# A change to a kernel

A Trainium2 kernel in raw Bass. Each change is traced through the code before it is run; then its result is given, and at the end why.

## The inputs

From the reference program:

~~~python
kernel_name = 'mk_gnn_preln_d1_gnn_r8_527e5a'
~~~

The reference program's inputs, by name, type and shape:

~~~text
x: float32 [12500, 32]
src: int32 [212500]
dst: int32 [212500]
edge_attr_16: float32 [212500, 16]
L0_gnn_W_bond: float32 [16, 1024]
L0_gnn_b_bond: float32 [1024]
L0_gnn_W_ih: float32 [96, 32]
L0_gnn_W_hh: float32 [96, 32]
L0_gnn_b_ih: float32 [96]
L0_gnn_b_hh: float32 [96]
~~~

## The kernel

This version passes the check below. Parts that the changes do not touch are left out, as marked.

~~~python
import concourse.bass as bass
from concourse import mybir
from contextlib import ExitStack
F32 = mybir.dt.float32
BF16 = mybir.dt.bfloat16
I32 = mybir.dt.int32
U32 = mybir.dt.uint32
ALU = mybir.AluOpType
ACT = mybir.ActivationFunctionType
AX = mybir.AxisListType
P = 128
D = 32
K = 16
REC = K + 2
STREAMS = 5
RSLOTS = 3
CT = 4
CB = 4
WB = 2
TRING = 8
STEPS = 4
EPS = 1e-5
def sizes(n_nodes, n_edges):
    blocks = -(-n_nodes // P)
    rounds = -(-n_edges // (P * STREAMS))
    rounds = -(-rounds // RSLOTS) * RSLOTS
    tiles = (n_edges + P * blocks) // P
    tiles = -(-tiles // (CT * CB)) * CT * CB
    return blocks, -(-blocks // 20) * 20, rounds, tiles
def gnn_kernel(nc, x, src, dst, bond, w_cat, b_cat, w_ih, w_hh, b_ih, b_hh, out, n_edges):
    n_nodes = x.shape[0]
    cols = src.shape[1]
    BLK, NBLK, ROUNDS, NT = sizes(n_nodes, n_edges)
    assert cols == STREAMS * ROUNDS
    NCH = NT // CT
    ITERS = NCH // CB
    HC = NBLK * D
    GW = 10 * D
    GROUPS = HC // GW
    full = n_nodes // P
    rest = n_nodes - full * P
    EVT = 2 * CT + NT + CT
    W1 = STREAMS * BLK
    rec_dram = nc.dram_tensor("rec_dram", (NT * P + cols, REC), F32, kind="Internal").ap()
    h_tab = nc.dram_tensor("h_tab", (NBLK * P, D), F32, kind="Internal").ap()
    ctx = ExitStack()
    with ctx:
        def sb(name, shape, dt=F32):
            return ctx.enter_context(nc.sbuf_tensor(name, shape, dt))
        def sem(name):
            return ctx.enter_context(nc.semaphore(name))
        arena = sb("arena", [P, max(cols * K, 3 * HC + 2 * D + TRING * 512 + WB * CT * 640 + 8 * GW)])
        bond_sb = arena[:, 0:cols * K].rearrange("p (c k) -> p c k", k=K)
# ... lines 54 to 59 left out
        ident_b = sb("ident_b", [P, P], BF16)
        below_f = sb("below_f", [P, P])
        ones_f = sb("ones_f", [P, P])
        k128_f = sb("k128_f", [1, P])
        zeros_b = sb("zeros_b", [P, W1], BF16)
        zeros_f = sb("zeros_f", [P, BLK])
        onehot_r = sb("onehot_r", [P, RSLOTS, STREAMS, BLK], BF16)
        prod = sb("prod", [P, STREAMS, BLK])
# ... lines 68 to 75 left out
        row_idx = sb("row_idx", [P, RSLOTS, STREAMS], U32)
        rec_st = sb("rec_st", [P, RSLOTS, STREAMS, REC])
        tile_f = sb("tile_f", [BLK, NT])
        start_tab = sb("start_tab", [1, NT], I32)
        evt_tab = sb("evt_tab", [1, EVT], I32)
        start_any = sb("start_any", [1, NCH], I32)
        evt_any = sb("evt_any", [1, NCH + 3], I32)
        tab_tmp = sb("tab_tmp", [1, 3, NCH + 3], I32)
        x_sb = sb("x_sb", [P, HC])
        hT = sb("hT", [P, max(HC, NT)])
        h_nrm = sb("h_nrm", [P, max(HC, NT)])
# ... lines 87 to 95 left out
        h_ring = sb("h_ring", [P, CB, CT * D])
# ... lines 97 to 100 left out
        cut = [0]
        def in_arena(width):
            cut[0] += width
            return arena[:, cut[0] - width:cut[0]]
# ... lines 105 to 108 left out
        t_ring = in_arena(TRING * 512)
# ... lines 110 to 112 left out
        ps = ctx.enter_context(nc.psum_tensor("ps", [P, 8 * 512], F32))
        cnt_ps = ps[:, 0:W1]
# ... lines 115 to 117 left out
        tab_ps = ps[0:1, 2048:4096]
        T_BANK, S_BANK, H_BANK, A_BANK = 0, 2 * 512, 4 * 512, 6 * 512
# ... lines 120 to 126 left out
        s_v = sem("s_v")
# ... lines 128 to 140 left out
        s_stg = sem("s_stg")
        s_scat = [sem(f"s_scat{u}") for u in range(RSLOTS)]
# ... lines 143 to 149 left out
        s_hps = sem("s_hps")
        s_dve = sem("s_dve")
        s_pe = sem("s_pe")
        s_mark = sem("s_mark")
        s_tc = sem("s_tc")
        s_con = sem("s_con")
        s_ac = sem("s_ac")
# ... lines 157 to 164 left out
        s_wd = sem("s_wd")
        s_out = sem("s_out")
        block = ctx.enter_context(nc.Block())
        MARKS = BLK + 1
        @block.sync
        def _(sp):
            sp.dma_start(src_i, src).then_inc(s_edge, 16)
            sp.dma_start(dst_i, dst).then_inc(s_edge, 16)
            sp.wait_ge(s_zero, 1)
            sp.dma_start(x_sb[:, 0:full * D].rearrange("p (s d) -> p s d", d=D),
                         x[0:full * P, :].rearrange("(s p) d -> p s d", p=P)).then_inc(s_ld, 16)
            if rest:
                sp.dma_start(x_sb[0:rest, full * D:(full + 1) * D], x[full * P:n_nodes, :]).then_inc(s_ld, 16)
            sp.dma_start(w_bond[:, :, :], w_cat.rearrange("(c p) i -> p c i", p=P)).then_inc(s_wd, 16)
            for q in range(4):
                a = slice(q * D, (q + 1) * D)
                sp.dma_start(w_diag[a, 0, a], b_cat).then_inc(s_wd, 16)
                for m, w in enumerate((w_ih, w_hh)):
                    sp.dma_start(w_diag[a, 1 + 3 * m:4 + 3 * m, a],
                                 w.rearrange("j (g i) -> j g i", g=3)).then_inc(s_wd, 16)
                for m, b in enumerate((b_ih, b_hh)):
                    with nc.allow_non_contiguous_dma(reason="biases by feature, 96 words"):
                        sp.dma_start(b_col[a, 3 * m:3 * m + 3], b.rearrange("(g i) -> i g", g=3)).then_inc(s_wd, 16)
            sp.wait_ge(s_zero, 2)
            sp.dma_start(rec_dram[0:NT * P, :].rearrange("(p r c) w -> p r (c w)", p=P, r=16),
                         blank.unsqueeze(1).broadcast_to([P, 16, (NT // 16) * REC])).then_inc(s_blank, 16)
            sp.wait_ge(s_blank, 16)
            sp.dma_start(arena[:, 0:cols * K], bond).then_inc(s_bond, 16)
            sp.wait_ge(s_hn, 1)
            sp.dma_start(h_tab.rearrange("(s p) d -> p s d", p=P),
                         h_nrm[:, 0:HC].rearrange("p (s d) -> p s d", d=D)).then_inc(s_hw, 16)
            def record_loads(step):
                with sp.Fori(0, ITERS) as i:
                    for b in range(CB):
                        sp.wait_ge(s_dve, step * NCH + i * CB + (b + 1))
                        sp.dma_start(rec_sb[:, b, :, :].rearrange("p t w -> p (t w)"),
                                     rec_dram[bass.ds(i * (CB * CT * P) + b * CT * P, CT * P), :].rearrange(
                                         "(p t) w -> p (t w)", p=P)).then_inc(s_rec[b], 16)
            for u in range(RSLOTS):
                sp.wait_ge(s_scat[u], 16 * STREAMS * (ROUNDS // RSLOTS))
            with sp.Fori(0, STEPS) as step:
                record_loads(step)
                sp.wait_ge(s_hn, step + 2)
                sp.dma_start(h_tab.rearrange("(s p) d -> p s d", p=P),
                             h_nrm[:, 0:HC].rearrange("p (s d) -> p s d", d=D)).then_inc(s_hw, 16)
            sp.wait_ge(s_hw, 16 * (STEPS + 1))
            sp.wait_ge(s_out, 1)
            sp.dma_start(out[0:full * P, :].rearrange("(s p) d -> p s d", p=P),
                         x_sb[:, 0:full * D].rearrange("p (s d) -> p s d", d=D)).then_inc(s_ld, 16)
            if rest:
                sp.dma_start(out[full * P:n_nodes, :], x_sb[0:rest, full * D:(full + 1) * D]).then_inc(s_ld, 16)
            sp.wait_ge(s_ld, 32 * (1 + (rest > 0)))
        @block.gpsimd
        def _(pool):
            nc.gpsimd.iota(col_f[:, :], [[1, P]], 0, 0, allow_small_or_imprecise_dtypes=True)
            nc.gpsimd.iota(row_f[:, :], [[0, 1]], 0, 1, allow_small_or_imprecise_dtypes=True)
            nc.gpsimd.iota(tile_f[:, :], [[1, NT]], 0, 0, allow_small_or_imprecise_dtypes=True)
            nc.gpsimd.iota(trash[:, :], [[1, cols]], NT * P, 0).then_inc(s_iota, 1)
            pool.wait_ge(s_iota, 1)
            nc.gpsimd.affine_select(out=trash[:, :], in_=trash[:, :], pattern=[[1, cols]], compare_op=ALU.is_ge,
                                    fill=0, base=-n_edges, channel_multiplier=cols).then_inc(s_iota, 1)
            pool.wait_ge(s_blank, 16)
            with pool.Fori(0, ROUNDS // RSLOTS) as i:
                for u in range(RSLOTS):
                    pool.wait_ge(s_idx, i * RSLOTS + u + 1)
                    pool.wait_ge(s_stg, i * RSLOTS + u + 1)
                    pool.nop(nofuse=True)
                    for g in range(STREAMS):
                        pool.indirect_dma_start(rec_dram, bass.IndirectOffsetOnAxis(row_idx[:, u, g:g + 1], 0),
                                                rec_st[:, u, g, :], None).then_inc(s_scat[u], 16)
            with pool.Fori(0, STEPS) as step:
                pool.wait_ge(s_hw, step * 16 + 16)
                pool.nop(nofuse=True)
                with pool.Fori(0, ITERS) as i:
                    for b in range(CB):
                        pool.wait_ge(s_rec[b], step * (16 * ITERS) + i * 16 + 16)
                        pool.wait_ge(s_pe, step * NCH + i * CB + (b + 1))
                        pool.nop(nofuse=True)
                        for j in range(CT):
                            pool.indirect_dma_start(
                                h_ring[:, b, j * D:(j + 1) * D], None, h_tab,
                                bass.IndirectOffsetOnAxis(rec_sb[:, b, j, K:K + 1].bitcast(U32), 0),
                            ).then_inc(s_gat[b], 16)
        @block.vector
        def _(dve):
            links = [0]
            def link(ins):
                links[0] += 1
                ins.then_inc(s_v, 1)
                dve.wait_ge(s_v, links[0])
            V = nc.vector
            V.memset(x_sb[:, :], 0.0)
            V.memset(w_diag[:, :, :], 0.0).then_inc(s_zero, 1)
            link(V.memset(blank, 0.0))
            V.memset(blank.rearrange("p (c w) -> p c w", w=REC)[:, :, REC - 1:REC], -1.0).then_inc(s_zero, 1)
            V.memset(ones_f[:, :], 1.0)
            V.memset(k128_f[:, :], float(P))
            V.memset(zeros_b[:, :], 0.0)
            V.memset(zeros_f[:, :], 0.0)
            V.memset(eps_t[:, :], EPS)
            V.memset(evt_tab[:, :], 0)
            dve.wait_ge(s_iota, 1)
            V.tensor_scalar(ident_f[:, :], col_f[:, :], row_f[:, 0:1], None, ALU.is_equal)
            V.tensor_scalar(ident_b[:, :], col_f[:, :], row_f[:, 0:1], None, ALU.is_equal)
# ... lines 269 to 274 left out
            with dve.Fori(0, ROUNDS // RSLOTS) as i:
                for u in range(RSLOTS):
                    dve.wait_ge(s_cnt, i * RSLOTS + u + 1)
                    for g in range(STREAMS):
                        ins = V.tensor_scalar(onehot_r[:, u, g, :], col_b[:, :],
                                              hi_f[:, bass.ds(i * RSLOTS + g * ROUNDS + u, 1)], None, ALU.is_equal)
                    ins.then_inc(s_oh, 1)
            dve.wait_ge(s_cnt, ROUNDS + RSLOTS)
            V.tensor_copy(cnt_sb[:, :, :], cnt_ps.rearrange("p (g b) -> p g b", b=BLK)).then_inc(s_cs, 1)
            dve.wait_ge(s_tot, 1)
            link(V.tensor_scalar(tiles_f[:, :], tot_ps, float(P - 1), None, ALU.add))
# ... lines 286 to 289 left out
            link(V.tensor_tensor_scan(ends_f[:, :], tiles_f[:, :], zeros_f[:, :], 0.0, ALU.add, ALU.add))
            V.tensor_tensor(first_f[:, :], ends_f[:, :], tiles_f[:, :], ALU.subtract).then_inc(s_first, 1)
            link(V.tensor_single_scalar(src_i, src_i, P - 1, ALU.bitwise_and))
            link(V.tensor_copy(place_f, src_i))
            NV = 5
            dve.wait_ge(s_base, 1)
            dve.wait_ge(s_iota, 2)
            v0 = links[0]
            with dve.Fori(0, ROUNDS // RSLOTS) as i:
                for u in range(RSLOTS):
                    v = i * (RSLOTS * NV) + (v0 + u * NV)
                    for g in range(STREAMS):
                        ins = V.tensor_scalar(onehot_r[:, u, g, :], col_b[:, :],
                                              hi_f[:, bass.ds(i * RSLOTS + g * ROUNDS + u, 1)], None, ALU.is_equal)
                    ins.then_inc(s_v, 1)
                    dve.wait_ge(s_v, v + 1)
                    dve.wait_ge(s_acc, i * RSLOTS + u + 1)
                    V.tensor_tensor(prod[:, :, :], base_ps.rearrange("p (g b) -> p g b", b=BLK),
                                    onehot_r[:, u, :, :], ALU.mult).then_inc(s_prod, 1)
                    dve.wait_ge(s_prod, i * RSLOTS + u + 1)
                    V.tensor_reduce(rank_f[:, :], prod[:, :, :], AX.X, ALU.add).then_inc(s_v, 1)
                    dve.wait_ge(s_v, v + 2)
                    V.tensor_copy(rank_i[:, 0, :], rank_f[:, :]).then_inc(s_v, 1)
                    dve.wait_ge(s_v, v + 3)
                    q = rank_i[:, 0, :]
                    V.tensor_scalar(rank_i[:, 1, :], q, P - 1, 2, ALU.bitwise_and, ALU.logical_shift_left)
                    V.tensor_scalar(rank_i[:, 2, :], q, 7, CT - 1, ALU.arith_shift_right, ALU.bitwise_and)
                    V.tensor_scalar(rank_i[:, 3, :], q, (1 << 24) - CT * P, None, ALU.bitwise_and).then_inc(s_v, 1)
                    dve.wait_ge(s_v, v + 4)
                    dve.wait_ge(s_scat[u], i * (16 * STREAMS))
                    V.tensor_tensor(rank_i[:, 1, :], rank_i[:, 1, :], rank_i[:, 2, :], ALU.bitwise_or)
                    V.tensor_tensor(rank_i[:, 3, :], rank_i[:, 3, :],
                                    trash[:, bass.ds(i * RSLOTS + u, STREAMS, ROUNDS)], ALU.bitwise_or).then_inc(s_v, 1)
                    now = bass.ds(i * RSLOTS + u, STREAMS, ROUNDS)
                    V.tensor_copy(rec_st[:, u, :, K].bitcast(I32), dst_i[:, now])
                    V.tensor_copy(rec_st[:, u, :, K + 1], place_f[:, now])
                    dve.wait_ge(s_v, v + 5)
                    V.tensor_tensor(row_idx[:, u, :].bitcast(I32), rank_i[:, 1, :], rank_i[:, 3, :],
                                    ALU.bitwise_or).then_inc(s_idx, 1)
            links[0] = v0 + NV * ROUNDS
            dve.wait_ge(s_fc, 1)
            link(V.tensor_copy(first_col[:, :], firstc_ps))
            V.tensor_scalar(tab_in, tile_f[:, :], first_col[:, 0:1], 2.0, ALU.is_ge, ALU.mult)
            link(V.tensor_scalar(same, tile_f[:, :], first_col[:, 0:1], None, ALU.is_equal))
            V.tensor_tensor(tab_in, tab_in, same, ALU.add).then_inc(s_tabin, 1)
            dve.wait_ge(s_tabps, 1)
            V.tensor_scalar(start_tab[:, :], tab_ps[:, 0:NT], -2.0, None, ALU.add)
            V.memset(evt_tab[:, 2 * CT + NT:2 * CT + NT + 1], 2 * BLK + 1)
            V.memset(evt_tab[:, 2 * CT + NT + 1:EVT], 2 * BLK)
            V.tensor_scalar(evt_tab[:, 2 * CT + 1:2 * CT + NT], tab_ps[:, 1:NT], -2.0, None, ALU.add).then_inc(s_v, 1)
            links[0] += 1
            dve.wait_ge(s_v, links[0])
            for tab, width, has in ((start_tab[:, :], NCH, start_any), (evt_tab[:, :], NCH + 3, evt_any)):
                first = tab.rearrange("o (c t) -> o c t", t=CT)[:, :, 0]
                last = tab.rearrange("o (c t) -> o c t", t=CT)[:, :, CT - 1]
                own, b0, b3 = (tab_tmp[:, c, 0:width] for c in range(3))
                V.tensor_single_scalar(own, first, 1, ALU.bitwise_and)
                V.tensor_single_scalar(b0, first, 1, ALU.arith_shift_right)
                link(V.tensor_single_scalar(b3, last, 1, ALU.arith_shift_right))
                link(V.tensor_tensor(b3, b3, b0, ALU.subtract))
                link(V.tensor_tensor(own, own, b3, ALU.add))
                link(V.tensor_single_scalar(own, own, 1, ALU.min))
                link(V.tensor_single_scalar(b0, b0, 1, ALU.logical_shift_left))
                link(V.tensor_tensor(has[:, :], b0, own, ALU.bitwise_or))
            V.memset(rank_f[:, :], 0.0).then_inc(s_tab, 1)
            dve.wait_ge(s_ld, 16 * (1 + (rest > 0)))
            x3 = x_sb[:, :].rearrange("p (s d) -> p s d", d=D)
# ... lines 357 to 362 left out
            link(V.tensor_tensor(y3, h3, h3, ALU.mult))
            V.tensor_reduce(stat[:, 0, :], y3, AX.X, ALU.add).then_inc(s_var, 1)
            dve.wait_ge(s_std, 1)
            link(V.reciprocal(stat[:, 3, :], stat[:, 2, :]))
            link(V.tensor_tensor(y3, h3, stat[:, 3, :].unsqueeze(2).broadcast_to(wide), ALU.mult))
            V.tensor_scalar(h_nrm[:, 0:HC], hT[:, 0:HC], 0.0, None, ALU.max).then_inc(s_hn, 1)
            dve.wait_ge(s_hn, 1)
            link(V.transpose(hT[:, 0:HC], h_nrm[:, 0:HC]))
            dve.wait_ge(s_wd, 16 * 21)
            link(V.tensor_tensor(b_sum[:, :], b_col[:, 0:2], b_col[:, 3:5], ALU.add))
            for u in range(RSLOTS):
                dve.wait_ge(s_scat[u], 16 * STREAMS * (ROUNDS // RSLOTS))
            dve.wait_ge(s_stg, ROUNDS)
            link(V.memset(arena[:, 0:2 * (D + HC)], 0.0))
            V.memset(rank_f[:, :], 0.0).then_inc(s_ok, 1)
# ... lines 378 to 381 left out
            NG = 4
            NS = NG * GROUPS
            with dve.Fori(0, STEPS) as step:
                with dve.Fori(0, ITERS) as i:
                    for b in range(CB):
                        dve.wait_ge(s_rec[b], step * (16 * ITERS) + i * 16 + 16)
                        dve.wait_ge(s_hps, step * NCH + i * CB + (b + 1))
                        dve.wait_ge(s_pe, step * NCH + i * CB + (b + 1 + CB - WB))
                        for j in range(CT):
                            c0 = H_BANK + b % 2 * 512 + j * D
# ... lines 392 to 396 left out
                            ins = V.tensor_scalar(onehots[:, w * P:(w + 1) * P], col_f[:, :],
                                                  rec_sb[:, b, j, K + 1:K + 2], None, ALU.is_equal)
                        ins.then_inc(s_dve, 1)
                dve.wait_ge(s_tc, step * BLK + BLK + 2)
                dve.wait_ge(s_ac, step * BLK + BLK)
                V.transpose(hsumT, hsum).then_inc(s_ht, 1)
                with dve.Fori(0, GROUPS // 2) as i:
                    for par in range(2):
                        cs = bass.ds(i * (2 * GW) + par * GW, GW)
                        dve.wait_ge(s_bx, step * GROUPS + i * 2 + par + 1)
                        V.tensor_tensor(aggT[:, cs], aggT[:, cs], ps[:, par * 512:par * 512 + GW],
                                        ALU.add).then_inc(s_agg, 1)
                with dve.Fori(0, GROUPS // 2) as i:
                    for par in range(2):
# ... lines 411 to 415 left out
                        dve.wait_ge(s_sig, g1)
                        V.scalar_tensor_tensor(t, h_n, b_col[:, 5:6], r, ALU.add, ALU.mult).then_inc(s_v, 1)
                        dve.wait_ge(s_v, v + 1)
                        V.tensor_tensor(t, t, i_n, ALU.add).then_inc(s_nin, 1)
                        dve.wait_ge(s_tanh, g1)
                        V.tensor_tensor(r, hT[:, cs], n, ALU.subtract).then_inc(s_v, 1)
                        dve.wait_ge(s_v, v + 2)
                        V.tensor_tensor(t, r, z, ALU.mult).then_inc(s_v, 1)
                        dve.wait_ge(s_v, v + 3)
                        V.tensor_tensor(hT[:, cs], t, n, ALU.add).then_inc(s_v, 1)
                dve.wait_ge(s_v, step * NS + (v1 + NS))
                dve.wait_ge(s_hw, step * 16 + 16)
                V.transpose(h_nrm[:, 0:HC], hT[:, 0:HC]).then_inc(s_hn, 1)
            dve.wait_ge(s_hn, STEPS + 1)
            V.tensor_tensor(x_sb[:, :], x_sb[:, :], h_nrm[:, 0:HC], ALU.add).then_inc(s_out, 1)
        @block.scalar
        def _(act):
            A = nc.scalar
            act.wait_ge(s_bond, 16)
            with act.Fori(0, ROUNDS // RSLOTS) as i:
                for u in range(RSLOTS):
                    act.wait_ge(s_scat[u], i * (16 * STREAMS))
                    A.copy(rec_st[:, u, :, 0:K], bond_sb[:, bass.ds(i * RSLOTS + u, STREAMS, ROUNDS), :]
                           ).then_inc(s_stg, 1)
            act.wait_ge(s_var, 1)
            A.activation(stat[:, 2, :], stat[:, 0, :], ACT.Sqrt, bias=eps_t[:, 0:1], scale=1.0 / D).then_inc(s_std, 1)
            act.sem_inc(s_tc, 2)
            act.wait_ge(s_ok, 1)
            def word(table, at):
                return act.value_load(table[0:1, bass.ds(at, 1)], min_val=0, max_val=2 * BLK + 1)
            def sums_out(step, chunk):
                with act.If(word(evt_any, chunk) & 1):
                    for j in range(CT):
                        mark = word(evt_tab, chunk * CT + j)
                        with act.If(mark & 1):
                            S = mark >> 1
                            act.wait_ge(s_mark, step * MARKS + S + 1)
                            act.wait_ge(s_con, step * BLK + S)
                            A.copy(t_ring[:, bass.ds(((S + 7) & 7) * 512, 512)],
                                   ps[:, bass.ds(((S + 1) & 1) * 512 + T_BANK, 512)])
                            A.copy(hsum_all[:, bass.ds(S * D, D)],
                                   ps[:, bass.ds(((S + 1) & 1) * 512 + S_BANK, D)]).then_inc(s_tc, 1)
                    act.nop(nofuse=True)
            def agg_out(step, chunk, bank):
                with act.If(word(evt_any, chunk) & 1):
                    last = word(evt_tab, chunk * CT + (CT - 1))
                    act.wait_ge(s_con, step * BLK + (last >> 1) + TRING)
                    act.nop(nofuse=True)
                    for j in range(CT):
                        mark = word(evt_tab, chunk * CT + j)
                        with act.If(mark & 1):
                            S = mark >> 1
                            a0 = A_BANK + bank * 512 + j * P
                            for q in range(4):
                                ins = A.copy(agg_all[q * D:(q + 1) * D, bass.ds(S * D, D)],
                                             ps[0:D, a0 + q * D:a0 + (q + 1) * D])
                            ins.then_inc(s_ac, 1)
                    act.nop(nofuse=True)
            act.wait_ge(s_tab, 1)
            with act.Fori(0, STEPS) as step:
                with act.Fori(0, ITERS) as i:
                    for b in range(CB):
                        act.wait_ge(s_gat[b], step * (16 * CT * ITERS) + i * (16 * CT) + 16 * CT)
                        act.wait_ge(s_dve, step * NCH + i * CB + (b + 1 + CB - 2))
                        h0 = H_BANK + b % 2 * 512
                        A.copy(ps[:, h0:h0 + CT * D], h_ring[:, b, :]).then_inc(s_hps, 1)
                        sums_out(step, i * CB + (b + 1))
                        agg_out(step, i * CB + b, b % 2)
                sums_out(step, NCH + 1)
                agg_out(step, NCH, 0)
                sums_out(step, NCH + 2)
                agg_out(step, NCH + 1, 1)
                agg_out(step, NCH + 2, 0)
                with act.Fori(0, GROUPS // 2) as i:
                    for par in range(2):
                        g1 = step * GROUPS + i * 2 + par + 1
                        act.wait_ge(s_gate, g1)
                        for c in range(2):
                            ins = A.activation(gates[:, par, c, :], ps[:, (par * 4 + c) * 512:(par * 4 + c) * 512 + GW],
                                               ACT.Sigmoid, bias=b_sum[:, c:c + 1])
                        ins.then_inc(s_sig, 1)
                        act.wait_ge(s_nin, g1 + 2)
                        A.activation(gates[:, par, 3, :], gates[:, par, 2, :], ACT.Tanh, bias=b_col[:, 2:3]
                                     ).then_inc(s_tanh, 1)
        @block.tensor
        def _(pe):
            T = nc.tensor
            def mm(o, lhsT, rhs, start, stop=True):
                return T.matmul(o, lhsT, rhs, start=start, stop=stop, skip_group_check=True)
            pe.wait_ge(s_const, 1)
            mm(cnt_ps, ident_b[:, :], zeros_b[:, :], True)
            pe.sem_inc(s_cnt, RSLOTS)
            with pe.Fori(0, ROUNDS // RSLOTS) as i:
                for u in range(RSLOTS):
                    pe.wait_ge(s_oh, i * RSLOTS + u + 1)
                    mm(cnt_ps, ident_b[:, :], onehot_r[:, u, :, :].rearrange("p g b -> p (g b)"), False).then_inc(s_cnt, 1)
            pe.wait_ge(s_cs, 1)
            for g in range(STREAMS):
                ins = mm(tot_ps, ones_f[:, :], cnt_sb[:, g, :], g == 0)
            ins.then_inc(s_tot, 1)
            mm(base_ps, below_f[:, :], cnt_sb[:, :, :].rearrange("p g b -> p (g b)"), True)
            base3 = base_ps.rearrange("p (g b) -> p g b", b=BLK)
# ... lines 518 to 522 left out
            mm(base3, k128_f[0:1, :], first_f[0:1, :].unsqueeze(1).broadcast_to([1, STREAMS, BLK]), False
               ).then_inc(s_base, 1)
            mm(firstc_ps, first_f[0:1, :], ones_f[0:1, 0:1], True).then_inc(s_fc, 1)
            pe.sem_inc(s_acc, 1)
            with pe.Fori(0, ROUNDS // RSLOTS) as i:
                for u in range(RSLOTS):
                    pe.wait_ge(s_prod, i * RSLOTS + u + 1)
                    mm(base_ps, ident_b[:, :], onehot_r[:, u, :, :].rearrange("p g b -> p (g b)"), False).then_inc(s_acc, 1)
            pe.wait_ge(s_tabin, 1)
            for c in range(0, NT, 512):
                ins = mm(tab_ps[:, c:min(c + 512, NT)], ones_f[0:BLK, 0:1], tab_in[:, c:min(c + 512, NT)], True)
            ins.then_inc(s_tabps, 1)
            pe.wait_ge(s_tab, 1)
            pe.wait_ge(s_wd, 16 * 21)
            pe.sem_inc(s_pe, CB)
            pe.sem_inc(s_con, TRING)
            def tile(b, j, S, start, mark=None):
                w = b % WB * CT + j
                onehot = onehots[:, w * P:(w + 1) * P]
                for c in range(4):
                    ins = mm(ps[:, bass.ds((S & 1) * 512 + (T_BANK + c * P), P)],
                             prods[:, w * 512 + c * P:w * 512 + (c + 1) * P], onehot, start and c == 0)
                    if mark is not None and c == 0:
                        ins.then_inc(mark, 1)
                return mm(ps[:, bass.ds((S & 1) * 512 + S_BANK, D)], onehot, h_ring[:, b, j * D:(j + 1) * D], start)
            def word(table, at):
                return pe.value_load(table[0:1, bass.ds(at, 1)], min_val=0, max_val=2 * BLK + 1)
            def apply_bond(step, chunk, bank):
                with pe.If(word(evt_any, chunk) & 1):
                    for j in range(CT):
                        mark = word(evt_tab, chunk * CT + j)
                        with pe.If(mark & 1):
                            S = mark >> 1
                            pe.wait_ge(s_tc, step * BLK + S + 2)
                            pe.nop(nofuse=True)
                            a0 = A_BANK + bank * 512 + j * P
                            for c in range(4):
                                ins = mm(ps[0:D, a0:a0 + P], w_bond[:, c, :],
                                         t_ring[:, bass.ds(((S + 7) & 7) * 512 + c * P, P)], c == 0, c == 3)
                            ins.then_inc(s_con, 1)
                    pe.nop(nofuse=True)
            def agg_read(step, chunk):
                pe.wait_ge(s_ac, step * BLK + (word(evt_tab, chunk * CT + (CT - 1)) >> 1))
                pe.nop(nofuse=True)
            with pe.Fori(0, STEPS) as step:
                with pe.Fori(0, ITERS) as i:
                    for b in range(CB):
                        here = word(start_any, i * CB + b)
                        pe.wait_ge(s_dve, step * NCH + i * CB + (b + 1 + CB))
                        pe.nop(nofuse=True)
                        with pe.If(here & 1):
                            for j in range(CT):
                                mark = word(start_tab, i * (CT * CB) + (CT * b + j))
                                S = mark >> 1
                                with pe.If(mark & 1):
                                    pe.wait_ge(s_tc, step * BLK + S + 1)
                                    pe.nop(nofuse=True)
                                    ins = tile(b, j, S, True, s_mark)
                                    if j == CT - 1:
                                        ins.then_inc(s_pe, 1)
                                with pe.Else():
                                    ins = tile(b, j, S, False)
                                    if j == CT - 1:
                                        ins.then_inc(s_pe, 1)
                            pe.nop(nofuse=True)
                        with pe.Else():
                            S = here >> 1
                            for j in range(CT):
                                ins = tile(b, j, S, False)
                            ins.then_inc(s_pe, 1)
                        apply_bond(step, i * CB + (b + 1), (b + 1) % 2)
                mm(ps[0:1, H_BANK:H_BANK + 1], ones_f[:, 0:1], ones_f[:, 0:1], True).then_inc(s_mark, 1)
                agg_read(step, NCH - 1)
                apply_bond(step, NCH + 1, 1)
                agg_read(step, NCH)
                apply_bond(step, NCH + 2, 0)
                pe.wait_ge(s_ht, step + 1)
                pe.nop(nofuse=True)
                with pe.Fori(0, GROUPS // 2) as i:
                    for par in range(2):
                        pe.wait_ge(s_agg, step * GROUPS + i * 2 + par + 1)
                        mm(ps[:, par * 512:par * 512 + GW], w_diag[:, 0, :], hsumT[:, bass.ds(i * (2 * GW) + par * GW, GW)],
                           True).then_inc(s_bx, 1)
                pe.wait_ge(s_agg, step * GROUPS + GROUPS + 2)
                pe.nop(nofuse=True)
                with pe.Fori(0, GROUPS // 2) as i:
                    for par in range(2):
# ... lines 610 to 615 left out
                        mm(bank[2], w_diag[:, 3, :], aggT[:, cs], True)
                        mm(bank[3], w_diag[:, 6, :], hT[:, cs], True).then_inc(s_gate, 1)
def kernel(x, src, dst, edge_attr_16, L0_gnn_W_bond, L0_gnn_b_bond, L0_gnn_W_ih, L0_gnn_W_hh, L0_gnn_b_ih, L0_gnn_b_hh):
    import numpy as np
# ... lines 620 to 625 left out
    def by_partition(a, fill):
        a = np.ascontiguousarray(a)
        return np.concatenate([a, np.full((pad, *a.shape[1:]), fill, a.dtype)]).reshape(P, -1)
    w_bond = np.asarray(L0_gnn_W_bond)
    ins = {
        "x": np.ascontiguousarray(x),
        "src": by_partition(src, 127 * P),
        "dst": by_partition(dst, 0),
        "bond": by_partition(edge_attr_16, 0),
        "w_cat": np.ascontiguousarray(w_bond.reshape(K, D, D).transpose(0, 2, 1)).reshape(K * D, D),
# ... lines 636 to 642 left out
    args = [nc.dram_tensor(f"in_{n}", a.shape, mybir.dt.from_np(a.dtype), kind="ExternalInput").ap() for n, a in ins.items()]
    out = nc.dram_tensor("out_0", (n_nodes, D), F32, kind="ExternalOutput").ap()
# ... lines 645 to 648 left out
~~~

## The check

Each version is built for the chip and then run in the instruction-level simulator with its race detector on. The run must end, and the outputs must be finite and agree with the reference within bounds. A version can fail by a data race, a semaphore race, a deadlock, NaN or inf, wrong values, a read of memory that it has not written, or a refusal by the build. The simulator fills memory that was never written with NaN and refuses most reads of bytes that still belong to an earlier tile.

## Change 1, to the kernel above

~~~diff
--- before.py
+++ after.py
@@ -39,7 +39,8 @@
     GROUPS = HC // GW
     full = n_nodes // P
     rest = n_nodes - full * P
-    EVT = 2 * CT + NT + CT
+    NW = NCH + 3 + 5
+    EV = BLK + 1
     W1 = STREAMS * BLK
     rec_dram = nc.dram_tensor("rec_dram", (NT * P + cols, REC), F32, kind="Internal").ap()
     h_tab = nc.dram_tensor("h_tab", (NBLK * P, D), F32, kind="Internal").ap()
@@ -61,7 +62,7 @@
         below_f = sb("below_f", [P, P])
         ones_f = sb("ones_f", [P, P])
         k128_f = sb("k128_f", [1, P])
-        zeros_b = sb("zeros_b", [P, W1], BF16)
+        zeros_512 = sb("zeros_512", [P, 512], BF16)
         zeros_f = sb("zeros_f", [P, BLK])
         onehot_r = sb("onehot_r", [P, RSLOTS, STREAMS, BLK], BF16)
         prod = sb("prod", [P, STREAMS, BLK])
@@ -76,11 +77,9 @@
         row_idx = sb("row_idx", [P, RSLOTS, STREAMS], U32)
         rec_st = sb("rec_st", [P, RSLOTS, STREAMS, REC])
         tile_f = sb("tile_f", [BLK, NT])
-        start_tab = sb("start_tab", [1, NT], I32)
-        evt_tab = sb("evt_tab", [1, EVT], I32)
-        start_any = sb("start_any", [1, NCH], I32)
-        evt_any = sb("evt_any", [1, NCH + 3], I32)
-        tab_tmp = sb("tab_tmp", [1, 3, NCH + 3], I32)
+        marks = sb("marks", [1, NW * CT], I32)
+        words = sb("words", [1, NW], I32)
+        tab_tmp = sb("tab_tmp", [1, 3, NW], I32)
         x_sb = sb("x_sb", [P, HC])
         hT = sb("hT", [P, max(HC, NT)])
         h_nrm = sb("h_nrm", [P, max(HC, NT)])
@@ -165,7 +164,6 @@
         s_wd = sem("s_wd")
         s_out = sem("s_out")
         block = ctx.enter_context(nc.Block())
-        MARKS = BLK + 1
         @block.sync
         def _(sp):
             sp.dma_start(src_i, src).then_inc(s_edge, 16)
@@ -259,10 +257,11 @@
             V.memset(blank.rearrange("p (c w) -> p c w", w=REC)[:, :, REC - 1:REC], -1.0).then_inc(s_zero, 1)
             V.memset(ones_f[:, :], 1.0)
             V.memset(k128_f[:, :], float(P))
-            V.memset(zeros_b[:, :], 0.0)
+            V.memset(zeros_512[:, :], 0.0)
             V.memset(zeros_f[:, :], 0.0)
             V.memset(eps_t[:, :], EPS)
-            V.memset(evt_tab[:, :], 0)
+            V.memset(marks[:, :], 0)
+            V.memset(words[:, :], 0)
             dve.wait_ge(s_iota, 1)
             V.tensor_scalar(ident_f[:, :], col_f[:, :], row_f[:, 0:1], None, ALU.is_equal)
             V.tensor_scalar(ident_b[:, :], col_f[:, :], row_f[:, 0:1], None, ALU.is_equal)
@@ -295,7 +294,7 @@
             dve.wait_ge(s_base, 1)
             dve.wait_ge(s_iota, 2)
             v0 = links[0]
-            with dve.Fori(0, ROUNDS // RSLOTS) as i:
+            def rank_rounds(i, again):
                 for u in range(RSLOTS):
                     v = i * (RSLOTS * NV) + (v0 + u * NV)
                     for g in range(STREAMS):
@@ -316,7 +315,8 @@
                     V.tensor_scalar(rank_i[:, 2, :], q, 7, CT - 1, ALU.arith_shift_right, ALU.bitwise_and)
                     V.tensor_scalar(rank_i[:, 3, :], q, (1 << 24) - CT * P, None, ALU.bitwise_and).then_inc(s_v, 1)
                     dve.wait_ge(s_v, v + 4)
-                    dve.wait_ge(s_scat[u], i * (16 * STREAMS))
+                    if again:
+                        dve.wait_ge(s_scat[u], i * (16 * STREAMS))
                     V.tensor_tensor(rank_i[:, 1, :], rank_i[:, 1, :], rank_i[:, 2, :], ALU.bitwise_or)
                     V.tensor_tensor(rank_i[:, 3, :], rank_i[:, 3, :],
                                     trash[:, bass.ds(i * RSLOTS + u, STREAMS, ROUNDS)], ALU.bitwise_or).then_inc(s_v, 1)
@@ -326,6 +326,9 @@
                     dve.wait_ge(s_v, v + 5)
                     V.tensor_tensor(row_idx[:, u, :].bitcast(I32), rank_i[:, 1, :], rank_i[:, 3, :],
                                     ALU.bitwise_or).then_inc(s_idx, 1)
+            rank_rounds(0, False)
+            with dve.Fori(1, ROUNDS // RSLOTS) as i:
+                rank_rounds(i, True)
             links[0] = v0 + NV * ROUNDS
             dve.wait_ge(s_fc, 1)
             link(V.tensor_copy(first_col[:, :], firstc_ps))
@@ -333,24 +336,15 @@
             link(V.tensor_scalar(same, tile_f[:, :], first_col[:, 0:1], None, ALU.is_equal))
             V.tensor_tensor(tab_in, tab_in, same, ALU.add).then_inc(s_tabin, 1)
             dve.wait_ge(s_tabps, 1)
-            V.tensor_scalar(start_tab[:, :], tab_ps[:, 0:NT], -2.0, None, ALU.add)
-            V.memset(evt_tab[:, 2 * CT + NT:2 * CT + NT + 1], 2 * BLK + 1)
-            V.memset(evt_tab[:, 2 * CT + NT + 1:EVT], 2 * BLK)
-            V.tensor_scalar(evt_tab[:, 2 * CT + 1:2 * CT + NT], tab_ps[:, 1:NT], -2.0, None, ALU.add).then_inc(s_v, 1)
-            links[0] += 1
-            dve.wait_ge(s_v, links[0])
-            for tab, width, has in ((start_tab[:, :], NCH, start_any), (evt_tab[:, :], NCH + 3, evt_any)):
-                first = tab.rearrange("o (c t) -> o c t", t=CT)[:, :, 0]
-                last = tab.rearrange("o (c t) -> o c t", t=CT)[:, :, CT - 1]
-                own, b0, b3 = (tab_tmp[:, c, 0:width] for c in range(3))
-                V.tensor_single_scalar(own, first, 1, ALU.bitwise_and)
-                V.tensor_single_scalar(b0, first, 1, ALU.arith_shift_right)
-                link(V.tensor_single_scalar(b3, last, 1, ALU.arith_shift_right))
-                link(V.tensor_tensor(b3, b3, b0, ALU.subtract))
-                link(V.tensor_tensor(own, own, b3, ALU.add))
-                link(V.tensor_single_scalar(own, own, 1, ALU.min))
-                link(V.tensor_single_scalar(b0, b0, 1, ALU.logical_shift_left))
-                link(V.tensor_tensor(has[:, :], b0, own, ALU.bitwise_or))
+            link(V.tensor_scalar(marks[:, 2 * CT:2 * CT + NT], tab_ps[:, 0:NT], -2.0, None, ALU.add))
+            V.memset(marks[:, 2 * CT + NT:2 * CT + NT + 1], 2 * BLK + 1)
+            link(V.memset(marks[:, 2 * CT + NT + 1:], 2 * BLK))
+            for j in range(CT):
+                mark = marks[:, :].rearrange("o (c t) -> o c t", t=CT)[:, :, j]
+                V.tensor_scalar(tab_tmp[:, 0, :], mark, 1, j, ALU.bitwise_and, ALU.logical_shift_left)
+                link(V.tensor_scalar(tab_tmp[:, 1, :], mark, 2, 3 + j, ALU.bitwise_and, ALU.logical_shift_left))
+                link(V.tensor_tensor(tab_tmp[:, 2, :], tab_tmp[:, 0, :], tab_tmp[:, 1, :], ALU.bitwise_or))
+                link(V.tensor_tensor(words[:, :], words[:, :], tab_tmp[:, 2, :], ALU.bitwise_or))
             V.memset(rank_f[:, :], 0.0).then_inc(s_tab, 1)
             dve.wait_ge(s_ld, 16 * (1 + (rest > 0)))
             x3 = x_sb[:, :].rearrange("p (s d) -> p s d", d=D)
@@ -397,8 +391,8 @@
                             ins = V.tensor_scalar(onehots[:, w * P:(w + 1) * P], col_f[:, :],
                                                   rec_sb[:, b, j, K + 1:K + 2], None, ALU.is_equal)
                         ins.then_inc(s_dve, 1)
-                dve.wait_ge(s_tc, step * BLK + BLK + 2)
-                dve.wait_ge(s_ac, step * BLK + BLK)
+                dve.wait_ge(s_tc, step * EV + EV + 1)
+                dve.wait_ge(s_ac, step * EV + EV)
                 V.transpose(hsumT, hsum).then_inc(s_ht, 1)
                 with dve.Fori(0, GROUPS // 2) as i:
                     for par in range(2):
@@ -432,39 +426,40 @@
         def _(act):
             A = nc.scalar
             act.wait_ge(s_bond, 16)
-            with act.Fori(0, ROUNDS // RSLOTS) as i:
+            def stage_bonds(i, u):
+                A.copy(rec_st[:, u, :, 0:K], bond_sb[:, bass.ds(i * RSLOTS + u, STREAMS, ROUNDS), :]).then_inc(s_stg, 1)
+            for u in range(RSLOTS):
+                stage_bonds(0, u)
+            with act.Fori(1, ROUNDS // RSLOTS) as i:
                 for u in range(RSLOTS):
                     act.wait_ge(s_scat[u], i * (16 * STREAMS))
-                    A.copy(rec_st[:, u, :, 0:K], bond_sb[:, bass.ds(i * RSLOTS + u, STREAMS, ROUNDS), :]
-                           ).then_inc(s_stg, 1)
+                    stage_bonds(i, u)
             act.wait_ge(s_var, 1)
             A.activation(stat[:, 2, :], stat[:, 0, :], ACT.Sqrt, bias=eps_t[:, 0:1], scale=1.0 / D).then_inc(s_std, 1)
-            act.sem_inc(s_tc, 2)
+            act.sem_inc(s_tc, 1)
             act.wait_ge(s_ok, 1)
-            def word(table, at):
-                return act.value_load(table[0:1, bass.ds(at, 1)], min_val=0, max_val=2 * BLK + 1)
-            def sums_out(step, chunk):
-                with act.If(word(evt_any, chunk) & 1):
+            def mark_at(at):
+                return act.value_load(marks[0:1, bass.ds(at, 1)], min_val=0, max_val=2 * BLK + 1)
+            def sums_out(step, word, chunk):
+                with act.If(word & 15):
                     for j in range(CT):
-                        mark = word(evt_tab, chunk * CT + j)
-                        with act.If(mark & 1):
-                            S = mark >> 1
-                            act.wait_ge(s_mark, step * MARKS + S + 1)
-                            act.wait_ge(s_con, step * BLK + S)
-                            A.copy(t_ring[:, bass.ds(((S + 7) & 7) * 512, 512)],
+                        with act.If(word & (1 << j)):
+                            S = mark_at(chunk * CT + j) >> 1
+                            act.wait_ge(s_mark, step * EV + S + 1)
+                            act.wait_ge(s_con, step * EV + S + 1)
+                            A.copy(t_ring[:, bass.ds((S & 7) * 512, 512)],
                                    ps[:, bass.ds(((S + 1) & 1) * 512 + T_BANK, 512)])
                             A.copy(hsum_all[:, bass.ds(S * D, D)],
                                    ps[:, bass.ds(((S + 1) & 1) * 512 + S_BANK, D)]).then_inc(s_tc, 1)
                     act.nop(nofuse=True)
-            def agg_out(step, chunk, bank):
-                with act.If(word(evt_any, chunk) & 1):
-                    last = word(evt_tab, chunk * CT + (CT - 1))
-                    act.wait_ge(s_con, step * BLK + (last >> 1) + TRING)
+            def agg_out(step, word, chunk, bank):
+                with act.If(word & 15):
+                    last = mark_at(chunk * CT + (CT - 1)) >> 1
+                    act.wait_ge(s_con, step * EV + last + (1 + TRING))
                     act.nop(nofuse=True)
                     for j in range(CT):
-                        mark = word(evt_tab, chunk * CT + j)
-                        with act.If(mark & 1):
-                            S = mark >> 1
+                        with act.If(word & (1 << j)):
+                            S = mark_at(chunk * CT + j) >> 1
                             a0 = A_BANK + bank * 512 + j * P
                             for q in range(4):
                                 ins = A.copy(agg_all[q * D:(q + 1) * D, bass.ds(S * D, D)],
@@ -472,20 +467,25 @@
                             ins.then_inc(s_ac, 1)
                     act.nop(nofuse=True)
             act.wait_ge(s_tab, 1)
+            act_words = [act.alloc_register(f"act_word{c}") for c in range(CB + 1)]
             with act.Fori(0, STEPS) as step:
                 with act.Fori(0, ITERS) as i:
+                    act.load(act_words, words[0:1, bass.ds(i * CB, CB + 1)])
+                    word = [act.snap(r) for r in act_words]
                     for b in range(CB):
                         act.wait_ge(s_gat[b], step * (16 * CT * ITERS) + i * (16 * CT) + 16 * CT)
                         act.wait_ge(s_dve, step * NCH + i * CB + (b + 1 + CB - 2))
                         h0 = H_BANK + b % 2 * 512
                         A.copy(ps[:, h0:h0 + CT * D], h_ring[:, b, :]).then_inc(s_hps, 1)
-                        sums_out(step, i * CB + (b + 1))
-                        agg_out(step, i * CB + b, b % 2)
-                sums_out(step, NCH + 1)
-                agg_out(step, NCH, 0)
-                sums_out(step, NCH + 2)
-                agg_out(step, NCH + 1, 1)
-                agg_out(step, NCH + 2, 0)
+                        sums_out(step, word[b + 1], i * CB + (b + 1))
+                        agg_out(step, word[b], i * CB + b, b % 2)
+                act.load(act_words[0:3], words[0:1, NCH:NCH + 3])
+                word = [act.snap(r) for r in act_words[0:3]]
+                sums_out(step, word[1], NCH + 1)
+                agg_out(step, word[0], NCH, 0)
+                sums_out(step, word[2], NCH + 2)
+                agg_out(step, word[1], NCH + 1, 1)
+                agg_out(step, word[2], NCH + 2, 0)
                 with act.Fori(0, GROUPS // 2) as i:
                     for par in range(2):
                         g1 = step * GROUPS + i * 2 + par + 1
@@ -503,7 +503,7 @@
             def mm(o, lhsT, rhs, start, stop=True):
                 return T.matmul(o, lhsT, rhs, start=start, stop=stop, skip_group_check=True)
             pe.wait_ge(s_const, 1)
-            mm(cnt_ps, ident_b[:, :], zeros_b[:, :], True)
+            mm(cnt_ps, ident_b[:, :], zeros_512[:, 0:W1], True)
             pe.sem_inc(s_cnt, RSLOTS)
             with pe.Fori(0, ROUNDS // RSLOTS) as i:
                 for u in range(RSLOTS):
@@ -536,66 +536,75 @@
             pe.wait_ge(s_wd, 16 * 21)
             pe.sem_inc(s_pe, CB)
             pe.sem_inc(s_con, TRING)
-            def tile(b, j, S, start, mark=None):
+            for bank in (T_BANK + 512, S_BANK + 512):
+                mm(ps[:, bank:bank + 512], ident_b[:, :], zeros_512[:, :], True)
+            def tile(b, j, odd, start=False):
                 w = b % WB * CT + j
                 onehot = onehots[:, w * P:(w + 1) * P]
                 for c in range(4):
-                    ins = mm(ps[:, bass.ds((S & 1) * 512 + (T_BANK + c * P), P)],
+                    ins = mm(ps[:, bass.ds(odd * 512 + (T_BANK + c * P), P)],
                              prods[:, w * 512 + c * P:w * 512 + (c + 1) * P], onehot, start and c == 0)
-                    if mark is not None and c == 0:
-                        ins.then_inc(mark, 1)
-                return mm(ps[:, bass.ds((S & 1) * 512 + S_BANK, D)], onehot, h_ring[:, b, j * D:(j + 1) * D], start)
-            def word(table, at):
-                return pe.value_load(table[0:1, bass.ds(at, 1)], min_val=0, max_val=2 * BLK + 1)
-            def apply_bond(step, chunk, bank):
-                with pe.If(word(evt_any, chunk) & 1):
+                    if start and c == 0:
+                        ins.then_inc(s_mark, 1)
+                return mm(ps[:, bass.ds(odd * 512 + S_BANK, D)], onehot, h_ring[:, b, j * D:(j + 1) * D], start)
+            def mark_at(at):
+                return pe.value_load(marks[0:1, bass.ds(at, 1)], min_val=0, max_val=2 * BLK + 1)
+            def add_chunk(step, word, chunk, b):
+                with pe.If(word & 15):
                     for j in range(CT):
-                        mark = word(evt_tab, chunk * CT + j)
-                        with pe.If(mark & 1):
-                            S = mark >> 1
-                            pe.wait_ge(s_tc, step * BLK + S + 2)
+                        odd = (word >> (4 + j)) & 1
+                        with pe.If(word & (1 << j)):
+                            S = mark_at(chunk * CT + j) >> 1
+                            pe.wait_ge(s_tc, step * EV + S + 1)
+                            pe.nop(nofuse=True)
+                            tile(b, j, odd, True)
+                        with pe.Else():
+                            tile(b, j, odd)
+                    mm(ps[0:1, H_BANK + b % 2 * 512 + CT * D:H_BANK + b % 2 * 512 + CT * D + 1],
+                       ident_b[:, 0:1], ident_b[:, 0:1], True).then_inc(s_pe, 1)
+                with pe.Else():
+                    with pe.If(word):
+                        for j in range(CT):
+                            ins = tile(b, j, 1)
+                        ins.then_inc(s_pe, 1)
+                    with pe.Else():
+                        for j in range(CT):
+                            ins = tile(b, j, 0)
+                        ins.then_inc(s_pe, 1)
+                    pe.nop(nofuse=True)
+            def apply_bond(step, word, chunk, bank):
+                with pe.If(word & 15):
+                    for j in range(CT):
+                        with pe.If(word & (1 << j)):
+                            S = mark_at(chunk * CT + j) >> 1
+                            pe.wait_ge(s_tc, step * EV + S + 2)
                             pe.nop(nofuse=True)
                             a0 = A_BANK + bank * 512 + j * P
                             for c in range(4):
                                 ins = mm(ps[0:D, a0:a0 + P], w_bond[:, c, :],
-                                         t_ring[:, bass.ds(((S + 7) & 7) * 512 + c * P, P)], c == 0, c == 3)
+                                         t_ring[:, bass.ds((S & 7) * 512 + c * P, P)], c == 0, c == 3)
                             ins.then_inc(s_con, 1)
                     pe.nop(nofuse=True)
             def agg_read(step, chunk):
-                pe.wait_ge(s_ac, step * BLK + (word(evt_tab, chunk * CT + (CT - 1)) >> 1))
+                pe.wait_ge(s_ac, step * EV + (mark_at(chunk * CT + (CT - 1)) >> 1) + 1)
                 pe.nop(nofuse=True)
+            pe_words = [pe.alloc_register(f"pe_word{c}") for c in range(CB + 1)]
             with pe.Fori(0, STEPS) as step:
                 with pe.Fori(0, ITERS) as i:
+                    pe.load(pe_words, words[0:1, bass.ds(i * CB + 1, CB + 1)])
+                    word = [pe.snap(r) for r in pe_words]
                     for b in range(CB):
-                        here = word(start_any, i * CB + b)
                         pe.wait_ge(s_dve, step * NCH + i * CB + (b + 1 + CB))
                         pe.nop(nofuse=True)
-                        with pe.If(here & 1):
-                            for j in range(CT):
-                                mark = word(start_tab, i * (CT * CB) + (CT * b + j))
-                                S = mark >> 1
-                                with pe.If(mark & 1):
-                                    pe.wait_ge(s_tc, step * BLK + S + 1)
-                                    pe.nop(nofuse=True)
-                                    ins = tile(b, j, S, True, s_mark)
-                                    if j == CT - 1:
-                                        ins.then_inc(s_pe, 1)
-                                with pe.Else():
-                                    ins = tile(b, j, S, False)
-                                    if j == CT - 1:
-                                        ins.then_inc(s_pe, 1)
-                            pe.nop(nofuse=True)
-                        with pe.Else():
-                            S = here >> 1
-                            for j in range(CT):
-                                ins = tile(b, j, S, False)
-                            ins.then_inc(s_pe, 1)
-                        apply_bond(step, i * CB + (b + 1), (b + 1) % 2)
+                        add_chunk(step, word[b + 1], i * CB + (b + 2), b)
+                        apply_bond(step, word[b], i * CB + (b + 1), (b + 1) % 2)
                 mm(ps[0:1, H_BANK:H_BANK + 1], ones_f[:, 0:1], ones_f[:, 0:1], True).then_inc(s_mark, 1)
+                pe.load(pe_words[0:2], words[0:1, NCH + 1:NCH + 3])
+                word = [pe.snap(r) for r in pe_words[0:2]]
                 agg_read(step, NCH - 1)
-                apply_bond(step, NCH + 1, 1)
+                apply_bond(step, word[0], NCH + 1, 1)
                 agg_read(step, NCH)
-                apply_bond(step, NCH + 2, 0)
+                apply_bond(step, word[1], NCH + 2, 0)
                 pe.wait_ge(s_ht, step + 1)
                 pe.nop(nofuse=True)
                 with pe.Fori(0, GROUPS // 2) as i:
~~~

### Trace

1. The diff in order.
 - `NW = NCH + 3 + 5`, `EV = BLK + 1`; `EVT` and `MARKS` go.
 - `zeros_b` becomes `zeros_512` [P, 512] BF16.
 - Four tables become `marks` [1, NW*CT] and `words` [1, NW]; `tab_tmp` widens.
 - Memsets of the new names.
 - DVE rank rounds: round group 0 is peeled, without its `s_scat[u]` wait.
 - `marks` and `words` are built.
 - DVE waits on `s_tc`, `s_ac` use EV.
 - ACT: bond staging peeled; `s_tc` seeded with 1; `sums_out`, `agg_out` use word bits; `t_ring` slot is `S & 7`; words are loaded into registers.
 - PE: zero matmuls into `T_BANK + 512` and `S_BANK + 512`; `tile` takes a parity; `add_chunk` is new, with a matmul into the H bank that carries `s_pe`; `apply_bond`, `agg_read` re-counted.

2. Are the peeled rounds safe? At i = 0 the old waits were for `s_scat[u]` >= 0, met at once. The loops from 1 still wait for 80*i. `stage_bonds(0, u)` writes slots that no scatter has read. DVE counts `v` run with i = 0 as an integer. Nothing lost.

3. Are the words right? A `marks` entry is 2S + start. `bitwise_and 1`, shift j gives bit j; `bitwise_and 2`, shift 3+j gives parity in bit 4+j (j = 3: 2<<6 = 128, bit 7). Tile t sits at `2 * CT + t`, so tile chunk n has word n+2. Tile 0 now counts as an event S = 0, and entry NT is 2*BLK+1, S = BLK: EV events per step. The `tab_tmp` write without a link is followed by a linked op, and DVE is in order, so its completion covers both; `words` is linked each j and then `s_tab` is raised. Both ACT and PE wait for `s_tab` before loading.

4. Word indices and bounds. ACT loads `i*CB .. i*CB+CB`, last index NCH; PE loads `i*CB+1 .. i*CB+5`, last NCH+1; tails reach NCH+2, and NW is NCH+8. `add_chunk(word[b+1], i*CB+b+2)` and `apply_bond(word[b], i*CB+b+1)` match chunk n and n-1. A chunk with no start has one S, so bits 4 to 7 are all set or all clear, and `pe.If(word)` picks the bank. The multi-register `load` then `snap` follows the rule for register values.

5. Event counts. `s_tc` starts at 1. PE start S waits `step*EV+S+1`, meaning events 0..S-1 are drained; S = 0 at step 0 needs 1 and has it; S = 1 needs 2, after event 0 has read bank 1. `s_mark`: start S gives S+1, the closing matmul gives EV. `s_con` seeded 8: `sums_out` waits S+1, so event S-8 has been consumed and slot `S & 7` is free. `agg_out` waits last+1+8, events 0..last. `agg_read` asks S+1 aggregates, without a seed. DVE asks `s_tc` EV+1 and `s_ac` EV at step 0. All agree; no deadlock appears.

6. What does event S = 0 read? Bank 1 of T and S. At step 0 the two zero matmuls wrote all 512 columns of each, after `s_tab`, and `s_mark` comes later on PE, whose matmuls complete in order. In later steps the banks hold older finite data. Results land in `hsum_all` and `agg_all` column group 0; the arena memset of `2 * (D + HC)` suggests a spare D-wide group, as before S began at 1. The slicing is among left-out lines. No NaN is visible.

7. The new matmul in `add_chunk` writes `ps[0:1, H_BANK + b % 2 * 512 + CT * D]`: partition 0, column 128 of H bank n%2, in the very bank where ACT copies `h_ring` (columns 0..127) and DVE reads. Is every other access of that bank ordered with it? DVE first. PE has waited `s_dve >= step*NCH + n+1+CB`; the consumers' counts all fit a hidden seed of CB, so DVE has finished chunk n. DVE's next use is chunk n+2, which waits `s_pe >= (n+2)+1+CB-WB = n+1+CB`, PE's chunk n finished. Closed for DVE.

8. ACT next. Its copy for chunk n+2 writes bank n%2 again. It waits `s_dve >= (n+2)+1+CB-2 = n+1+CB`: DVE chunk n, the same event that releases PE into chunk n. It also waits `s_gat` for n+2; Pool had waited `s_pe >= n+3`, with seed 4 meaning PE chunk n-2 finished. Neither covers PE's chunk n.

9. Could earlier ACT work order it? In its iteration n+1 ACT runs `sums_out` for tile chunk n, waiting on `s_mark`, raised by the first matmul (`c == 0`) of the starting tile; the rest of that tile, the later tiles and the new matmul come after. Then `agg_out` for tile chunk n-1 waits on `s_con` from an `apply_bond` that PE issues after `add_chunk` of chunk n. That would close it, but only when chunk n-1 holds an event.

10. Numbers for chunk 0, every step. Words 0 and 1 come from `marks` 0..7, zero, so `agg_out` for index 1 waits for nothing. Word 2 bit 0 is set, so PE takes the starts branch: tile 0's first matmul raises `s_mark` to 1, then at least 19 more matmuls, then the write to bank 4, column 128. ACT, after `s_mark >= 1`, drains event 0 and goes to `A.copy(ps[:, 2048:2176], h_ring[:, 2, :])`, chunk 2, needing `s_dve` 5 (DVE chunk 0) and gathers that the seed of `s_pe` already allowed. No semaphore from PE's closing matmul reaches ACT first. Same bank 4, same quadrant 0, PE write against ACT write.

11. Does it matter that the columns differ? The Trainium skill's PSUM page says two engines on one bank and quadrant collide whatever the addresses, hardware does not arbitrate, and the guard must be by bank. The old code put `s_pe` on a tile matmul in the T/S banks; its closing H-bank matmul came after the loop, with all copies of the step behind it. Later chunks with a start whose predecessor has none repeat the hazard.

12. Weighing: tables, counts and initial values close. The unordered pair in step 10 exists in every step from its first chunk, and depends on the detector judging PSUM by bank rather than by byte. It is the first fault to be met, so the forecast is a data race through a PSUM bank conflict between the new `s_pe` matmul and ACT's `h_ring` copy two chunks on. The remaining doubt is whether that overlap is reported.

Verdict before the run: it fails with a data race (chance of passing: 27 in 100).

### Result

The version failed with a data race.

~~~text
PsumBankConflict: PSUM bank conflict (core 0): PE WRITE(ps) and the earlier Activation WRITE(ps) both use PSUM bank 4, partitions 0-31, and nothing orders them: the earlier instruction is Activation instruction #339 and engine PE is only synchronized with Activation instructions through #335.
Prior Instruction I-2214 : ACT TensorCopy wait:S[s_dve]>=R[Activation_tmp_2211] out=[dt.float32@ps_set+2048:[[4096, 128], [1, 128]]] in=[dt.float32@h_ring_set+256:[[512, 128], [1, 128]]]  update:S[s_hps]++1
Current Instruction I-4980 :  PE Matmult out=[dt.float32@ps_set+2176:[[4096, 1], [1, 1]]] in=[dt.bfloat16@ident_b_set:[[128, 128], [1, 1]], dt.bfloat16@ident_b_set:[[128, 128], [1, 1]]] start_tensor_calc=True stop_tensor_calc=True tile_size=(128, 32) tile_position=(0, 0)  update:S[s_pe]++1
~~~

## Trying a fix

Step 10 found this. PE's write at `ps_set+2176` with `s_pe` is `add_chunk`'s closing matmul for b = 0; Activation's write at `ps_set+2048` from `h_ring_set+256` is the copy for b = 2. Activation #339 is unordered, PE knowing only through #335. The count must leave the H banks.

~~~diff
--- before.py
+++ after.py
@@ -558,9 +558,12 @@
                             pe.wait_ge(s_tc, step * EV + S + 1)
                             pe.nop(nofuse=True)
-                            tile(b, j, odd, True)
+                            ins = tile(b, j, odd, True)
+                            if j == CT - 1:
+                                ins.then_inc(s_pe, 1)
                         with pe.Else():
-                            tile(b, j, odd)
-                    mm(ps[0:1, H_BANK + b % 2 * 512 + CT * D:H_BANK + b % 2 * 512 + CT * D + 1],
-                       ident_b[:, 0:1], ident_b[:, 0:1], True).then_inc(s_pe, 1)
+                            ins = tile(b, j, odd)
+                            if j == CT - 1:
+                                ins.then_inc(s_pe, 1)
+                    pe.nop(nofuse=True)
                 with pe.Else():
                     with pe.If(word):
~~~

Each path through the last tile raises `s_pe` exactly once, on the matmul that reads `h_ring` last and writes the S bank, so Pool and DVE keep their counts and no PE write to an H bank remains inside the chunk loop. The closing matmul after the loop stands behind the last event counts, as before. The remaining risk is a fault this one hid, in the new event 0 or in later steps; the recounted waits make that the smaller likelihood. Chance of passing: 84 in 100.

The patched version passed the check.

The pass confirms that taking the closing matmul out of `add_chunk` removes the conflict; the patched version was not run on a chip. It cures the fault and gives up only the single increment placed after both branches. "The count must leave the H banks" is too strong: an ACT wait on `s_pe` would also order the copy. The matmul after the loop is ordered by PE's last `s_dve` wait, not by "the last event counts".

## Why change 1 failed

The rule is that two engines conflict by PSUM bank and quadrant, not by address; it stands in the message and on the Trainium skill's PSUM page. Before the change `s_pe` rode on matmuls into the S banks, and PE wrote no H bank inside the chunk loop. By that page an overlap on a chip raises `PSUM_COLLISION` and mostly drops ACT's write, so a run on a chip can give wrong values (not run).

The trace in hindsight. The forecast was right. Step 10 decided it, resting on steps 8 and 9. Steps 7, 8 and 10 rested on a `s_dve` seed of CB that is left out, and step 6 partly on left-out slicing. The result settles step 12's doubt whether the detector judges by bank: disjoint columns were reported. The pass of the patched version shows that the tables, counts and peeled rounds hold under this check. The repeats of the conflict in later chunks and steps were not shown by a run.

To carry over. When a semaphore increment is moved onto an added matmul, check which PSUM bank its output falls in, and order it against every engine using that bank and quadrant, even at other columns. Look especially at a later chunk's writer that shares its release condition with the matmul.
